# A change to a kernel

A Trainium2 kernel in raw Bass. Each change is traced through the code before it is run; then its result is given, and at the end why.

## The inputs

The reference program's inputs, by name, type and shape:

~~~text
L0_attn_x: float32 [1, 2048, 512]
L0_attn_Win: float32 [64, 512]
L0_attn_bin: float32 [64]
L0_attn_ln1_w: float32 [4, 64]
L0_attn_ln1_b: float32 [4, 64]
L0_attn_phz_re: float32 [4, 64]
L0_attn_phz_im: float32 [4, 64]
L0_attn_lc_re: float32 [4, 64]
L0_attn_lc_im: float32 [4, 64]
L0_attn_sc_lin: float32 [4, 64]
L0_attn_ln2_w: float32 [4, 64]
L0_attn_ln2_b: float32 [4, 64]
L0_attn_W1: float32 [4, 256, 64]
L0_attn_b1: float32 [4, 256]
L0_attn_W2: float32 [4, 64, 256]
L0_attn_b2: float32 [4, 64]
L0_attn_lnl_w: float32 [64]
L0_attn_lnl_b: float32 [64]
L0_attn_Wout: float32 [512, 64]
L0_attn_bout: float32 [512]
L0_ffn_codebook: float32 [8192, 8]
L0_ffn_idx_gate: int32 [1376, 64]
L0_ffn_idx_up: int32 [1376, 64]
L0_ffn_idx_down: int32 [512, 172]
~~~

## The kernel

This version passes the check below. Parts that the changes do not touch are left out, as marked.

~~~python
from contextlib import ExitStack
import numpy as np
import concourse.bass as bass
from concourse import mybir
F32 = mybir.dt.float32
F32R = mybir.dt.float32r
I32 = mybir.dt.int32
U16 = mybir.dt.uint16
ALU = mybir.AluOpType
ACT = mybir.ActivationFunctionType
P = 128
EPS = 1e-5
TINY = 1e-30
LN1_W, LN1_B, SC_LIN, LN2_W, LN2_B, B2, PHZ_RE, PHZ_IM, LC_RE, LC_IM, B1 = range(11)
PER_LAYER = 12
COS_C, SIN_C, DECAY, STATE0, B1P, B2C = 12, 13, 14, 15, 16, 18
LAYER_COLS = 19
def build(nc, a, out):
    L, D = a["L0_attn_ln1_w"].shape
    T, V = a["L0_attn_x"].shape[1:]
    FF = a["L0_attn_W1"].shape[1]
    CB, CS = a["L0_ffn_codebook"].shape
    INNER = a["L0_ffn_idx_gate"].shape[0]
    C = 512
    NC = T // C
    NT = T // P
    TPC = C // P
    KT = V // P
    FK = FF // P
    FULL = INNER // P
    REST = INNER - FULL * P
    TILES = FULL + 1
    JG = V // CS
    JD = P // CS
    JP = 2 * JG
    GROUPS = JP // JD
    QUADS = JP // 4
    POOLED = {k * GROUPS + 7: ahead for k, ahead in zip(
        range(3, FULL), ((3, 0), (5, 3), (6, 3), (7, 2), (8, 1), (9, 0), (9, 3)))}
    ALL_QUADS = TILES * QUADS - 4 * len(POOLED)
    LOW = 512
    LT = LOW // P
    HIGH = CB // LOW
    NL = L * PER_LAYER
    LNL_W, LNL_B, BIN, ROWS = NL, NL + 1, NL + 2, NL + 3
    ITEMS = L * NC
    WRING = 19
    BCS = 4
    RING = 3
    SUB = 32
    CHOSEN = 5
    BURST = 4
    AT_QUAD, AT_SUMS = 2, 3
    FIRST_STEP = 5
    EARLY = 8
    PAIRED = 10
    SLOTS = ITEMS + 6
    AHEAD_QUADS = EARLY + PAIRED + SLOTS
    SHARES = (7, 5)
    TURN_DOWN = (4, 3)
    TURN_LAST = 20
    FIRST_DOWN = 13
    def shares_of(k):
        return SHARES[0] if k == FULL - 1 else SHARES[k % 2]
    def last_of(k):
        return NC + 1 if k % 2 and k < FULL - 1 else NC
    def turn_slot(k):
        return TURN_LAST if k == FULL - 1 else TURN_DOWN[k % 2]
    def quads_in(t):
        first = EARLY + t + min(t, PAIRED)
        return range(first, first + (2 if t < PAIRED else 1))
    def cand_of(quad):
        first = EARLY + PAIRED + ITEMS
        return quad % 3 if quad < first else (quad - first) % 2 if quad < AHEAD_QUADS else (quad - AHEAD_QUADS) % 3
    def cand_freed_by(quad):
        return max((q for q in range(quad) if cand_of(q) == cand_of(quad)), default=-1)
    def quads_of(k):
        first = AHEAD_QUADS
        for n in range(k + 1):
            ring = WRING + GROUPS * n
            most = min(ALL_QUADS, 4 * (ring - sum(p < ring for p in POOLED)))
            left = FULL - n
            count = min(most - first, -(-(ALL_QUADS - first) // left))
            if n == k:
                return range(first, first + count)
            first += count
    def gathers_at(quad):
        for k in range(1, FULL - 1, 2):
            if quad in quads_of(k)[FIRST_DOWN:]:
                return AT_SUMS
        return AT_QUAD
    def group_of(quad):
        group = quad // 4
        for pooled in sorted(POOLED):
            group += group >= pooled
        return group
    def width(quad):
        return P if group_of(quad) // GROUPS < FULL else REST
    def pooled_by(quad):
        before = group_of(quad) - 1
        return before if before in POOLED else None
    x_in = a["L0_attn_x"][0].rearrange("(t p) v -> p t v", p=P)
    y_out = out[0].rearrange("(t p) v -> p t v", p=P)
    ctx = ExitStack()
    setup_ctx = ExitStack()
    attn_ctx = ExitStack()
    parts = nc.dram_tensor("index_parts", (FULL, QUADS, 2, 4, P), U16).ap()
    parts_rest = nc.dram_tensor("index_parts_rest", (QUADS, 2, 4, REST), U16).ap()
    with ctx:
        def sb(name, shape, dt=F32, where=ctx):
            return where.enter_context(nc.sbuf_tensor(name, shape, dt))
        def sem(name):
            return ctx.enter_context(nc.semaphore(name))
        bank = [ctx.enter_context(nc.psum_tensor(f"bank{i}", [P, 512], F32)) for i in range(5)]
        cand = [ctx.enter_context(nc.psum_tensor(f"cand{i}", [P, 512], F32)) for i in range(3)]
        turned_x1 = (bank[2], cand[2])
        x = sb("x", [P, NT, V])
        ident = sb("ident", [P, P])
        stage_down = [sb(f"stage_down{b}", [P, KT, P]) for b in range(RING)]
        idx_down = sb("idx_down", [P, KT, INNER // CS], I32)
        mv = sb("mv", [P, NT, 2])
        rstd = sb("rstd", [P, NT])
        shift = sb("shift", [P, NT])
        eps = sb("eps", [P, 1])
        book = [sb(f"book{p}", [P, LT, CS * HIGH], F32R) for p in range(2)]
        adder = sb("adder", [P, 2 * SUB - CS])
        low_of = sb("low_of", [P, LT])
        high_of = sb("high_of", [P, 1])
        one_hot = [sb(f"one_hot{b}", [P, LT, 4 * P], F32R) for b in range(2)]
        chosen = [sb(f"chosen{b}", [P, 4 * P]) for b in range(CHOSEN)]
        bc = [sb(f"bc{b}", [P, 2 * 4 * P], U16) for b in range(BCS)]
        w = [sb(f"w{g}", [P, 2, P], F32R) for g in range(WRING)]
        stage_gate = sb("stage_gate", [P, P])
        idx_gate = sb("idx_gate", [P, len(POOLED), JD], I32)
        with setup_ctx, attn_ctx:
            def st(name, shape, dt=F32):
                return sb(name, shape, dt, setup_ctx)
            def at(name, shape, dt=F32):
                return sb(name, shape, dt, attn_ctx)
            xt = [st(f"xt{b}", [P, KT, C]) for b in range(2)]
            idx_high = st("idx_high", [P, TILES, JP])
            idx_low = st("idx_low", [P, TILES, JP])
            book_in = st("book_in", [P, HIGH, LT, CS])
            iota_low = st("iota_low", [P, LT], I32)
            iota_m = st("iota_m", [P, 1], I32)
# ... lines 146 to 183 left out
        for c in range(NC):
            x1t_hi.append(sb(f"x1t_hi{c}", [P, KT, C], F32R))
            x1t_lo.append(sb(f"x1t_lo{c}", [P, KT, C], F32R))
        act_hi = sb("act_hi", [P, 2, T], F32R)
        act_lo = sb("act_lo", [P, 2, T], F32R)
        wd = [sb(f"wd{b}", [P, 2, V], F32R) for b in range(2)]
        prod = sb("prod", [P, 2, C])
        act_rest = [b[:, :, :].rearrange("p q n -> p (q n)") for b in one_hot]
        wd_rest = x1t_hi[0][:, 0:2, :]
        def act_of(k):
            return (act_hi[:, k % 2, :], act_lo[:, k % 2, :]) if k < FULL else act_rest
        def wd_of(k):
            return wd[k % 2] if k < FULL else wd_rest
        sem_names = """consts_made masks_made iotas_made eps_made means_made centre_made
            first_index_in index_in index_down_in index_gate_in idx_cleared first_split idx_split rows_in x_in0 x_in1 x_in2 x_in3 w_in bout_in book_in
            parts_turned parts_kept parts_out0 parts_out1 parts_out2 turned_x x_kept turned_w w_kept rows_turned cols_made sums_made b1_made bout_sum bout_made
            h_sum h_begun phase_sqrt phase_tanh q_made mag_made link layer_made book_made
            sq1_made var1 rs1_made normed1 silu_made turned_back scanned damped rotated state_kept mixed h_mid
            sq2_made var2 rs2_made normed2 spread ff_made ff_back h_made hn_made
            attn_out x_added stats_made aggregated rstd_made shift_made x1_made x1_turned x1_hi x1_lo
            bc_in0 bc_in1 bc_in2 bc_in3 one_hot_made candidates chosen_made summed picked_hi picked_lo
            gate_in down_in0 down_in1 down_in2 turned_down w_hi w_lo gate_made up_made gate_silu product act_hi_made act_lo_made
            down_made down_added out_normed stored""".split()
        s = {n: sem(n) for n in sem_names}
        ROW_DMAS = 10 + FK + 3
        block = ctx.enter_context(nc.Block())
        @block.sync
        def _(sp):
            ig, iu = a["L0_ffn_idx_gate"], a["L0_ffn_idx_up"]
            idn = a["L0_ffn_idx_down"].rearrange("(q p) j -> p q j", p=P)
            last = FULL * P
            def spread_parts(quad):
                n, slot = divmod(4 * group_of(quad) + quad % 4, QUADS)
                nw = width(quad)
                sp.wait_ge(s[f"parts_out{n % 3}"], 32 * (n // 3 + 1))
                if quad >= BCS:
                    sp.wait_ge(s["chosen_made"], quad - BCS + 1)
                whole = parts[n] if n < FULL else parts_rest
                src = whole[slot:slot + 1].rearrange("o m j p -> o (m j p)").to_broadcast([P, 8 * nw])
                sp.dma_start(bc[quad % BCS][:, 0:8 * nw], src).then_inc(s[f"bc_in{quad % BCS}"], 16)
            def parts_out(k):
                sp.wait_ge(s["parts_kept"], k + 1)
                whole, nw = (parts[k], P) if k < FULL else (parts_rest, REST)
                for m in range(2):
                    sp.dma_start(whole[:, m, :, :], parts_t[k % 3][:, m, 0:nw]).then_inc(s[f"parts_out{k % 3}"], 16)
            sp.dma_start(raw[:, 0, 0:JG], iu[0:P, :]).then_inc(s["first_index_in"], 16)
            sp.dma_start(raw[:, 0, JG:JP], ig[0:P, :]).then_inc(s["first_index_in"], 16)
# ... lines 231 to 253 left out
            for n, group in enumerate(POOLED):
                tile, g = divmod(group, GROUPS)
                sp.dma_start(idx_gate[:, n, :], ig[tile * P:(tile + 1) * P, (g - KT) * JD:(g - KT + 1) * JD]).then_inc(s["index_gate_in"], 16)
            for quad in range(BCS, EARLY - 1):
                spread_parts(quad)
# ... lines 259 to 270 left out
        def _(pool):
            pool.memset(ident[:, :], 0.0).then_inc(s["consts_made"], 1)
            pool.memset(perm[:, :], 0.0).then_inc(s["consts_made"], 1)
            pool.wait_ge(s["consts_made"], 2)
# ... lines 275 to 279 left out
            pool.affine_select(out=perm[:, :], in_=perm[:, :], compare_op=ALU.not_equal, fill=1.0, base=D,
                               pattern=[[-1, P]], channel_multiplier=1).then_inc(s["masks_made"], 1)
            pool.memset(adder[:, :], 0.0).then_inc(s["consts_made"], 1)
            pool.wait_ge(s["consts_made"], 3)
            block8 = adder[:, SUB - CS:SUB]
# ... lines 285 to 288 left out
            pool.affine_select(out=block8, in_=block8, compare_op=ALU.is_ge, fill=0.0, base=0,
                               pattern=[[-HIGH, CS]], channel_multiplier=1).then_inc(s["masks_made"], 1)
            pool.wait_ge(s["masks_made"], 4)
            pool.affine_select(out=block8, in_=block8, compare_op=ALU.is_ge, fill=0.0, base=HIGH - 1,
                               pattern=[[HIGH, CS]], channel_multiplier=-1).then_inc(s["masks_made"], 1)
            pool.wait_ge(s["index_down_in"], 16)
            steps = iter([quad for quad in range(AHEAD_QUADS + FIRST_STEP, ALL_QUADS) for n in range(gathers_at(quad))])
            begun_at = [None]
            def in_step():
                quad = next(steps)
                if quad != begun_at[0]:
                    pool.wait_ge(s["candidates"], quad + 1)
                begun_at[0] = quad
            def gather_gate(n, group):
                if n == 0:
                    pool.wait_ge(s["index_gate_in"], 16 * len(POOLED))
                else:
                    pool.wait_ge(s["summed"], list(POOLED)[n - 1] + 1)
                for j in range(JD):
                    if n:
# ... lines 309 to 314 left out
            def gather_down(k, q):
# ... lines 316 to 326 left out
                if k < RING and q == KT - 1:
                    pool.wait_ge(s[f"down_in{k}"], 16 * KT * columns)
            for k in range(TILES):
                for q in range(KT):
# ... lines 331 to 337 left out
        def _(act):
            def load_x(c):
                act.dma_start(x[:, c * TPC:(c + 1) * TPC, :], x_in[:, c * TPC:(c + 1) * TPC, :]).then_inc(s[f"x_in{c}"], 16)
# ... lines 341 to 348 left out
            def root(dst, src):
                return act.activation(dst, src, ACT.Abs_reciprocal_sqrt, bias=eps[0:dst.shape[0], :])
            def keep_parts(k, src):
                act.wait_ge(s["parts_turned"], k + 1)
                if k >= 3:
                    act.wait_ge(s[f"parts_out{k % 3}"], 32 * (k // 3))
                act.activation(parts_t[k % 3][:, :, :], src[0:JP, 0:2 * P].rearrange("j (m p) -> j m p", m=2), ACT.Copy
                               ).then_inc(s["parts_kept"], 1)
            def keep_x(t, src):
                act.wait_ge(s["turned_x"], t + 1)
                c = t // TPC
                if c >= 2:
                    act.wait_ge(s["h_sum"], c - 1)
                act.activation(xt[c % 2][:, :, (t % TPC) * P:(t % TPC + 1) * P], src[:, :].rearrange("p (k n) -> p k n", k=KT), ACT.Copy
                               ).then_inc(s["x_kept"], 1)
            def keep_w(n, dst, src):
                act.wait_ge(s["turned_w"], n)
                act.activation(dst, src, ACT.Copy).then_inc(s["w_kept"], 1)
            def keep_h(c, src):
                act.wait_ge(s["h_sum"], c + 1)
                act.activation(h[:, c * C:(c + 1) * C], src[:, :], ACT.Identity, bias=last_cols[:, 3:4]).then_inc(s["h_begun"], 1)
            def keep_picked(group):
                tile, g = divmod(group, GROUPS)
                nw = P if tile < FULL else REST
                act.wait_ge(s["summed"], group + 1)
                if group >= WRING:
                    act.wait_ge(s["up_made"], NC * ((group - WRING) // GROUPS + 1))
                act.activation(w[group % WRING][:, 0, 0:nw], bank[3 + group % 2][:, 0:nw], ACT.Copy).then_inc(s["picked_hi"], 1)
            def square1(i):
                if i < NC:
                    act.wait_ge(s["h_begun"], i + 1)
                else:
                    act.wait_ge(s["h_made"], i - NC + 1)
                if i:
                    act.wait_ge(s["var1"], i)
                c = i % NC
                act.activation(sq1, h[:, c * C:(c + 1) * C], ACT.Square).then_inc(s["sq1_made"], 1)
            keep_parts(0, bank[0])
            keep_x(0, bank[1])
            keep_x(1, bank[2])
            keep_x(2, bank[0])
            keep_x(3, bank[1])
            keep_w(1, w1t[:, 0:2, :].rearrange("p l f -> p (l f)"), bank[2][:, 0:2 * P])
# ... lines 392 to 417 left out
            def normalize(t, shifted, signal):
                act.wait_ge(s["shift_made"], shifted)
                act.activation(x[:, t, :], x[:, t, :], ACT.Identity, bias=shift[:, t:t + 1], scale=rstd[:, t:t + 1]).then_inc(s[signal], 1)
            def keep_x1(t):
                act.wait_ge(s["x1_turned"], t + 1)
                act.activation(x1t_hi[t // TPC][:, :, (t % TPC) * P:(t % TPC + 1) * P],
                               turned_x1[t % 2][:, :].rearrange("p (k n) -> p k n", k=KT), ACT.Copy).then_inc(s["x1_hi"], 1)
            kept = 1
            for t in range(SLOTS):
# ... lines 427 to 478 left out
            def down_hi(k, n):
                act.wait_ge(s["turned_down"], k + 1)
                act.activation(wd_of(k)[0:n, 0, :], bank[2][0:n, :], ACT.Copy).then_inc(s["w_hi"], 1)
            def silu(k, n, c):
                done = NC * k + c
                act.wait_ge(s["gate_made"], done + 1)
                if done >= 2:
                    act.wait_ge(s["act_lo_made"], done - 1)
                act.activation(prod[0:n, c % 2, :], bank[0][0:n, :], ACT.Silu).then_inc(s["gate_silu"], 1)
            def product_hi(k, n, c):
                act.wait_ge(s["product"], NC * k + c + 1)
                act.activation(act_of(k)[0][0:n, c * C:(c + 1) * C], prod[0:n, c % 2, :], ACT.Copy).then_inc(s["act_hi_made"], 1)
            for k in range(FULL):
                shares = shares_of(k)
                quads = quads_of(k)
                for slot, quad in enumerate(quads):
                    if quad % 4 == 0:
                        keep_picked(group_of(quad - 1))
                    if quad % 4 == 3 and pooled_by(quad):
                        keep_picked(pooled_by(quad))
                    c, share = divmod(slot, shares)
                    if c < NC and share == shares // 2:
                        silu(k, P, c)
                    if 1 <= c < last_of(k) and share == 1:
                        product_hi(k, P, c - 1)
                    if slot == turn_slot(k):
                        down_hi(k, P)
                if k % 2 == 0:
                    product_hi(k, P, NC - 1)
            keep_picked(TILES * GROUPS - 1)
            product_hi(FULL - 1, P, NC - 1)
            def out_roots(tiles, n, measured):
                act.wait_ge(s["aggregated"], NT + measured)
                tiles = slice(tiles, tiles + n)
                root(rstd[:, tiles], mv[:, tiles, 1:2].rearrange("p t o -> p (t o)")).then_inc(s["rstd_made"], 1)
            def out_chunk(c):
                out_roots(c * TPC, TPC, (c + 1) * TPC)
                for t in range(c * TPC, (c + 1) * TPC):
                    normalize(t, NT + c + 1, "out_normed")
# ... lines 518 to 530 left out
        def _(pe):
            def mm(dst, lhs, rhs, start=True, stop=True):
                return pe.matmul(dst, lhs, rhs, start=start, stop=stop)
            def exact3(dst, wt, v, start, stop):
                mm(dst, wt[0], v[0], start, False)
                mm(dst, wt[0], v[1], False, False)
                return mm(dst, wt[1], v[0], False, stop)
            def turn_parts(k, dst):
                for m, part in enumerate((idx_low, idx_high)):
                    done = pe.transpose(dst[0:JP, m * P:(m + 1) * P], part[:, k, :], ident[:, :])
                done.then_inc(s["parts_turned"], 1)
            def turn_x(t, dst):
                if t % TPC == 0:
                    pe.wait_ge(s[f"x_in{t // TPC}"], 16)
                for k in range(KT):
                    done = pe.transpose(dst[:, k * P:(k + 1) * P], x[:, t, k * P:(k + 1) * P], ident[:, :])
                done.then_inc(s["turned_x"], 1)
            def h_in(c, dst):
                pe.wait_ge(s["x_kept"], (c + 1) * TPC)
                for k in range(KT):
                    done = mm(dst[:, :], wint[:, k, :], xt[c % 2][:, k, :], k == 0, k == KT - 1)
                done.then_inc(s["h_sum"], 1)
            def candidates(quad):
                nw = 4 * width(quad)
                pe.wait_ge(s["one_hot_made"], quad + 1)
                if cand_freed_by(quad) >= 0:
                    pe.wait_ge(s["chosen_made"], cand_freed_by(quad) + 1)
                if quad == AHEAD_QUADS + 2:
                    pe.wait_ge(s["x1_lo"], NT)
                for m in range(2):
                    for q in range(LT):
                        done = mm(cand[cand_of(quad)][:, 0:nw], book[m][:, q, :], one_hot[quad % 2][:, q, 0:nw],
                                  m == 0 and q == 0, m == 1 and q == LT - 1)
                done.then_inc(s["candidates"], 1)
            def add_up(quad):
                group = group_of(quad)
                if quad % 4 < 3:
                    return
                nw = width(quad)
                pe.wait_ge(s["chosen_made"], quad + 1)
                if group >= 2:
                    pe.wait_ge(s["picked_lo"], group - 1)
                for n in range(4):
                    for jj in range(4):
                        done = mm(bank[3 + group % 2][jj * SUB:(jj + 1) * SUB, 0:nw], adder[:, SUB - CS - CS * n:2 * SUB - CS - CS * n],
                                  chosen[(quad - 3 + n) % CHOSEN][:, jj * nw:(jj + 1) * nw], n == 0, n == 3)
                done.then_inc(s["summed"], 1)
            def turn_gate(group):
                pe.wait_ge(s["gate_in"], 16 * JD * (list(POOLED).index(group) + 1))
                pe.wait_ge(s["picked_lo"], group - 1)
                pe.transpose(bank[3 + group % 2][:, 0:P], stage_gate[:, :], ident[:, :]).then_inc(s["summed"], 1)
            pe.wait_ge(s["masks_made"], 1)
            pe.wait_ge(s["first_split"], 1)
            turn_parts(0, bank[0])
            turn_x(0, bank[1])
            turn_x(1, bank[2])
            pe.wait_ge(s["parts_kept"], 1)
            turn_x(2, bank[0])
            pe.wait_ge(s["x_kept"], 1)
            turn_x(3, bank[1])
            pe.wait_ge(s["w_in"], 64)
            for half, (dst, free) in enumerate(((bank[2], 2), (bank[0], 3))):
                pe.wait_ge(s["x_kept"], free)
                for n in range(4):
                    done = mm(dst[n % FK * D:(n % FK + 1) * D, n // FK * P:(n // FK + 1) * P], w1_in[:, half * 4 + n, :], ident[:, :])
                done.then_inc(s["turned_w"], 1)
            pe.wait_ge(s["centre_made"], 1)
            pe.wait_ge(s["x_kept"], 4)
            for n in range(4):
                done = mm(bank[1][:, n * P:(n + 1) * P], w2_in[:, n // FK, (n % FK) * P:(n % FK + 1) * P], centre[0:D, :])
            done.then_inc(s["turned_w"], 1)
            pe.wait_ge(s["w_kept"], 1)
            for n in range(4, 8):
                done = mm(bank[2][:, (n - 4) * P:(n - 3) * P], w2_in[:, n // FK, (n % FK) * P:(n % FK + 1) * P], centre[0:D, :])
            done.then_inc(s["turned_w"], 1)
            pe.wait_ge(s["w_kept"], 2)
            for k in range(KT):
                done = mm(bank[0][:, k * P:(k + 1) * P], win_in[:, k * P:(k + 1) * P], centre[0:D, :])
            done.then_inc(s["turned_w"], 1)
            pe.wait_ge(s["w_kept"], 3)
            for k in range(KT):
                done = pe.transpose(bank[1][0:D, k * P:(k + 1) * P], wout_in[:, k, :], ident[:, :])
            done.then_inc(s["turned_w"], 1)
            pe.wait_ge(s["rows_in"], 16 * ROW_DMAS)
            pe.wait_ge(s["w_kept"], 4)
            pe.transpose(bank[2][:, 0:ROWS], rows[:, :], ident[0:ROWS, 0:ROWS]).then_inc(s["rows_turned"], 1)
            pe.wait_ge(s["cols_made"], 1)
            pe.wait_ge(s["w_kept"], 5)
# ... lines 619 to 621 left out
            for l in range(L):
                mm(bank[0][:, 8 + l:9 + l], centre[0:D, :], cols[0:D, l, B2:B2 + 1])
            mm(bank[0][:, 12:13], centre[0:D, :], last_cols[0:D, 2:3]).then_inc(s["sums_made"], 1)
            pe.wait_ge(s["w_kept"], 6)
            mm(bank[1][0:1, :], last_cols[0:D, 1:2], woutt[0:D, :]).then_inc(s["bout_sum"], 1)
            pe.wait_ge(s["b1_made"], 1)
            h_in(0, bank[2])
# ... lines 629 to 679 left out
            def turn_x1(tile):
                pe.wait_ge(s["x1_made"], tile + 1)
                if tile >= 2:
                    pe.wait_ge(s["x1_lo"], tile - 1)
                elif tile:
                    pe.wait_ge(s["chosen_made"], cand_freed_by(AHEAD_QUADS + 2) + 1)
                else:
                    pe.wait_ge(s["ff_made"], ITEMS)
                for k in range(KT):
                    done = pe.transpose(turned_x1[tile % 2][:, k * P:(k + 1) * P], x[:, tile, k * P:(k + 1) * P], ident[:, :])
                done.then_inc(s["x1_turned"], 1)
            def project(tile):
                c = tile // TPC
                pe.wait_ge(s["hn_made"], c + 1)
                if tile >= 2:
                    pe.wait_ge(s["x_added"], tile - 1)
                pe.wait_ge(s["h_made"], min(ITEMS, ITEMS - 1 + c))
                pe.wait_ge(s["ff_made"], ITEMS)
                pe.wait_ge(s["rs1_made"], min(ITEMS + NC, ITEMS + c + 2))
                mm(bank[tile % 2][:, :], hn[c % 2][:, (tile % TPC) * P:(tile % TPC + 1) * P], woutt[:, :]).then_inc(s["attn_out"], 1)
            for t in range(SLOTS):
                quad, *second = quads_in(t)
                if t < ITEMS and t % NC:
                    pe.wait_ge(s["scanned"], t)
                    if t >= 3:
                        pe.wait_ge(s["ff_made"], t - 2)
                    mm(bank[2][:, 0:1], turn[:, t // NC, :], g[:, C - 1:C]).then_inc(s["rotated"], 1)
                if 0 <= t - 1 < ITEMS:
                    pe.wait_ge(s["damped"], t)
                    if t >= 4:
                        pe.wait_ge(s["h_made"], t - 3)
                    mm(bank[0][:, :], mix[:, (t - 1) // NC, :], d).then_inc(s["mixed"], 1)
                if t < ITEMS + NC:
                    pe.wait_ge(s["sq1_made"], t + 1)
                    if t >= 3:
                        pe.wait_ge(s["ff_made"], min(ITEMS, t - 2))
                    if t >= ITEMS + 2:
                        pe.wait_ge(s["x_added"], (t - ITEMS - 1) * TPC)
                    mm(bank[1][:, :], mean_p[:, :], sq1).then_inc(s["var1"], 1)
                if 0 <= t - 2 < ITEMS:
                    pe.wait_ge(s["sq2_made"], t - 1)
                    if t < ITEMS and t % NC:
                        pe.wait_ge(s["state_kept"], t // NC * (NC - 1) + t % NC)
                    if t >= 3:
                        pe.wait_ge(s["ff_made"], t - 2)
                    mm(bank[2][:, :], mean_p[:, :], sq2[t % 2]).then_inc(s["var2"], 1)
                if 0 <= t - ITEMS - 2 < NC:
                    for n in range(2):
# ... lines 728 to 738 left out
                if 0 <= t - 2 < ITEMS:
# ... lines 740 to 742 left out
                    for k in range(FK):
                        half = slice(k * D, (k + 1) * D)
                        done = mm(bank[1 + k][:, :], w1t[half, (t - 2) // NC, :], g2[half, :])
                    done.then_inc(s["spread"], 1)
                if 0 <= t - ITEMS - 2 < NC:
# ... lines 748 to 752 left out
                for quad in second:
                    candidates(quad)
                    add_up(quad - 1)
            def turn_down(k, n):
                if k % 2 or k == FULL:
                    pe.wait_ge(s["w_lo"], k)
                elif k:
                    pe.wait_ge(s["down_added"], NT * (k // 2))
                else:
                    pe.wait_ge(s["x1_lo"], NT)
                pe.wait_ge(s[f"down_in{k % RING}"], 16 * KT * (k // RING * JD + n // CS))
                for q in range(KT):
                    done = pe.transpose(bank[2][0:n, q * P:(q + 1) * P], stage_down[k % RING][:, q, 0:n], ident[:, :])
                done.then_inc(s["turned_down"], 1)
            def hidden(k, n, c, share, shares):
                done = NC * k + c
                count = 2 * KT * 3
                for m in range(share * count // shares, (share + 1) * count // shares):
                    is_up, (q, part) = m // (KT * 3), divmod(m % (KT * 3), 3)
                    first, last = m % (KT * 3) == 0, m % (KT * 3) == KT * 3 - 1
                    wt = w[(k * GROUPS + (q if is_up else KT + q)) % WRING]
                    dst, made, seen = (1, "up_made", "product") if is_up else (0, "gate_made", "gate_silu")
                    if m == 0 and c == 0:
                        pe.wait_ge(s["picked_lo"], (k + 1) * GROUPS)
                    if m == 0 and k == 0:
                        pe.wait_ge(s["x1_lo"], (c + 1) * TPC)
                    if first and done:
                        pe.wait_ge(s[seen], done)
                    if first and not done:
                        pe.wait_ge(s["x_added"], NT)
                    now = mm(bank[dst][0:n, :], wt[:, part // 2, 0:n], (x1t_hi, x1t_lo, x1t_hi)[part][c][:, q, :], first, last)
                    if last:
                        now.then_inc(s[made], 1)
            def down(k, tiles, t, banks):
                i = (k - 1) // 2
                if t == 0:
                    pe.wait_ge(s["w_lo"], k + 1)
                if t % TPC == 0:
                    pe.wait_ge(s["act_hi_made"], NC * k + t // TPC + 1)
                    pe.wait_ge(s["act_lo_made"], NC * k + t // TPC + 1)
                if t >= len(banks):
                    pe.wait_ge(s["down_added"], NT * i + t + 1 - len(banks))
                tok = slice(t * P, (t + 1) * P)
                for m, tile in enumerate(tiles):
                    n = P if tile < FULL else REST
                    hi, lo = act_of(tile)
                    done = exact3(banks[t % len(banks)], (hi[0:n, tok], lo[0:n, tok]),
                                  (wd_of(tile)[0:n, 0, :], wd_of(tile)[0:n, 1, :]), m == 0, m == len(tiles) - 1)
                done.then_inc(s["down_made"], 1)
            for k in range(FULL):
                shares = shares_of(k)
                quads = quads_of(k)
                for slot in range(len(quads) + 1):
                    if slot < len(quads):
                        candidates(quads[slot])
                        add_up(quads[slot] - 1)
                        if quads[slot] % 4 == 2 and pooled_by(quads[slot]):
                            turn_gate(pooled_by(quads[slot]))
                    if 1 <= slot <= NC * shares:
                        c, share = divmod(slot - 1, shares)
                        hidden(k, P, c, share, shares)
                    if slot == turn_slot(k):
                        turn_down(k, P)
                    if k % 2 and k < FULL - 1 and 0 <= slot - FIRST_DOWN < NT:
                        down(k, (k - 1, k), slot - FIRST_DOWN, (bank[2][:, :],))
            add_up(ALL_QUADS - 1)
            for c in range(NC + 1):
                if c < NC:
                    hidden(FULL, REST, c, 0, 1)
                if c == 0:
                    turn_down(FULL, REST)
                else:
                    for t in range((c - 1) * TPC, c * TPC):
                        down(FULL, (FULL - 2, FULL - 1, FULL), t, (bank[2][:, :], cand[0][:, :], cand[1][:, :], cand[2][:, :]))
        @block.vector
        def _(v):
            chained = [0]
            def link(ins):
                chained[0] += 1
                ins.then_inc(s["link"], 1)
                v.wait_ge(s["link"], chained[0])
            def tt(o, x0, x1, op):
                return v.tensor_tensor(o, x0, x1, op)
            def by_quad(buf, k0, k1):
                return buf[:, k0:k1, :].rearrange("p k (g q j) -> p (k g) q j", q=4, j=4)
            def strided(buf, k0, k1):
                return buf[:, k0:k1, :].rearrange("p k (g j q) -> p (k g) q j", q=4, j=4)
            def one_hots(quad):
                nw = 4 * width(quad)
                v.wait_ge(s[f"bc_in{quad % BCS}"], 16 * (quad // BCS + 1))
                if quad >= 2:
                    v.wait_ge(s["candidates"], quad - 1)
                for q in range(LT):
                    done = v.tensor_scalar(one_hot[quad % 2][:, q, 0:nw], bc[quad % BCS][:, 0:nw], low_of[:, q:q + 1], None,
                                           ALU.is_equal)
                done.then_inc(s["one_hot_made"], 1)
            def keep_rest(group):
                nw = P if group // GROUPS < FULL else REST
                place = w[group % WRING]
                v.wait_ge(s["picked_hi"], group + 1)
                tt(place[:, 1, 0:nw], bank[3 + group % 2][:, 0:nw], place[:, 0, 0:nw].bitcast(F32), ALU.subtract
                   ).then_inc(s["picked_lo"], 1)
            def choose(quad):
                nw = 4 * width(quad)
                v.wait_ge(s["candidates"], quad + 1)
                if quad >= CHOSEN:
                    v.wait_ge(s["summed"], group_of(quad - CHOSEN) + 1)
                v.scalar_tensor_tensor(chosen[quad % CHOSEN][:, 0:nw], bc[quad % BCS][:, nw:2 * nw], high_of[:, 0:1], cand[cand_of(quad)][:, 0:nw],
                                       ALU.is_equal, ALU.mult).then_inc(s["chosen_made"], 1)
                if quad % 4 == 2 and quad > 4:
                    keep_rest(group_of(quad - 4))
                if quad % 4 == 3 and pooled_by(quad):
                    keep_rest(pooled_by(quad))
            v.memset(raw[REST:P, FULL, :], 0).then_inc(s["idx_cleared"], 1)
            v.memset(eps[:, :], EPS).then_inc(s["eps_made"], 1)
            v.memset(mean_p[:, :], 1.0 / P).then_inc(s["means_made"], 1)
# ... lines 869 to 880 left out
            v.wait_ge(s["iotas_made"], 2)
            v.scalar_tensor_tensor(centre[:, :], ident[:, :], -1.0 / D, perm[:, :], ALU.add, ALU.add).then_inc(s["centre_made"], 1)
            v.tensor_copy(low_of[:, :], iota_low[:, :])
            link(v.tensor_scalar(iota_m[:, :], iota_m[:, :], HIGH - 1, None, ALU.bitwise_and))
# ... lines 885 to 890 left out
            S = [small[:, n, :] for n in range(12)]
# ... lines 892 to 913 left out
            for q in range(LT):
                link(v.tensor_copy(book[0][:, q, :].rearrange("p (e h) -> p h e", e=CS), book_in[:, :, q, :]))
                tt(book[1][:, q, :].rearrange("p (e h) -> p h e", e=CS), book_in[:, :, q, :],
                   book[0][:, q, :].rearrange("p (e h) -> p h e", e=CS).bitcast(F32), ALU.subtract).then_inc(s["book_made"], 1)
            one_hots(0)
            v.wait_ge(s["bout_sum"], 1)
# ... lines 920 to 924 left out
            def unit(k, x0, y0):
                tt(S[0], x0, x0, ALU.mult)
                link(tt(S[1], y0, y0, ALU.mult))
                link(tt(S[4], S[0], S[1], ALU.add))
                link(v.tensor_scalar(S[0], S[4], -0.5, 1.5, ALU.mult, ALU.add))
                tt(cosp[:, :, k], x0, S[0], ALU.mult)
                link(tt(sinp[:, :, k], y0, S[0], ALU.mult))
# ... lines 932 to 997 left out
            def measure(t, n):
                stats = (stats_in if n < NT else stats_out)[:, t, :]
                v.bn_stats(stats, x[:, t, :]).then_inc(s["stats_made"], 1)
                v.wait_ge(s["stats_made"], n + 1)
                v.bn_aggr(mv[:, t, :], stats).then_inc(s["aggregated"], 1)
            def make_shift(first, n, roots):
                v.wait_ge(s["rstd_made"], roots)
                tiles = slice(first, first + n)
                v.scalar_tensor_tensor(shift[:, tiles], mv[:, tiles, 0:1].rearrange("p t o -> p (t o)"), -1.0, rstd[:, tiles],
                                       ALU.mult, ALU.mult).then_inc(s["shift_made"], 1)
            def keep_lo(t):
                v.wait_ge(s["x1_hi"], t + 1)
                tok = slice((t % TPC) * P, (t % TPC + 1) * P)
                tt(x1t_lo[t // TPC][:, :, tok], turned_x1[t % 2][:, :].rearrange("p (k n) -> p k n", k=KT),
                   x1t_hi[t // TPC][:, :, tok].bitcast(F32), ALU.subtract).then_inc(s["x1_lo"], 1)
            for t in range(SLOTS):
                quad, *second = quads_in(t)
# ... lines 1015 to 1090 left out
                for quad in second:
                    choose(quad)
            def down_lo(k, n):
                v.wait_ge(s["w_hi"], k + 1)
                tt(wd_of(k)[0:n, 1, :], bank[2][0:n, :], wd_of(k)[0:n, 0, :].bitcast(F32), ALU.subtract).then_inc(s["w_lo"], 1)
            def product(k, n, c):
                v.wait_ge(s["up_made"], NC * k + c + 1)
                v.wait_ge(s["gate_silu"], NC * k + c + 1)
                pc = prod[0:n, c % 2, :]
                tt(pc, pc, bank[1][0:n, :], ALU.mult).then_inc(s["product"], 1)
            def product_lo(k, n, c):
                v.wait_ge(s["act_hi_made"], NC * k + c + 1)
                tok = slice(c * C, (c + 1) * C)
                tt(act_of(k)[1][0:n, tok], prod[0:n, c % 2, :], act_of(k)[0][0:n, tok].bitcast(F32), ALU.subtract
                   ).then_inc(s["act_lo_made"], 1)
            def add_down(i, t, banks):
                v.wait_ge(s["down_made"], NT * i + t + 1)
                tt(x[:, t, :], x[:, t, :], banks[t % len(banks)], ALU.add).then_inc(s["down_added"], 1)
            for k in range(FULL):
                shares = shares_of(k)
                quads = quads_of(k)
                for slot, quad in enumerate(quads):
                    if slot == 0 and k % 2:
                        product(k - 1, P, NC - 1)
                    if quad + 1 < ALL_QUADS:
                        one_hots(quad + 1)
                    if slot == 0 and k % 2:
                        product_lo(k - 1, P, NC - 1)
                    if slot == turn_slot(k) + 1:
                        down_lo(k, P)
                    if k % 2 and k < FULL - 1 and 0 <= slot - 1 - FIRST_DOWN < NT:
                        add_down(k // 2, slot - 1 - FIRST_DOWN, (bank[2][:, :],))
                    choose(quad)
                    c, share = divmod(slot, shares)
                    if 1 <= c < last_of(k) and share == 1:
                        product(k, P, c - 1)
                    if 1 <= c < last_of(k) and share == 2:
                        product_lo(k, P, c - 1)
                if k % 2 and k < FULL - 1:
                    for t in range(len(quads) - 1 - FIRST_DOWN, NT):
                        add_down(k // 2, t, (bank[2][:, :],))
            product(FULL - 1, P, NC - 1)
            keep_rest(TILES * GROUPS - 1)
            product_lo(FULL - 1, P, NC - 1)
            last_pair = FULL // 2 - 1
            for c in range(NC + 1):
                if c < NC:
                    product(FULL, REST, c)
                    product_lo(FULL, REST, c)
                if c == 0:
                    down_lo(FULL, REST)
                if c >= 2:
                    make_shift((c - 2) * TPC, TPC, NT + c - 1)
                if c:
                    for t in range((c - 1) * TPC, c * TPC):
                        add_down(last_pair, t, (bank[2][:, :], cand[0][:, :], cand[1][:, :], cand[2][:, :]))
                        v.wait_ge(s["down_added"], NT * last_pair + t + 1)
                        measure(t, NT + t)
# ... lines 1149 to 1151 left out
_INS = ["L0_attn_x", "L0_attn_Win", "L0_attn_bin", "L0_attn_ln1_w", "L0_attn_ln1_b", "L0_attn_phz_re", "L0_attn_phz_im",
# ... lines 1153 to 1155 left out
def kernel(**inputs):
# ... lines 1157 to 1160 left out
    for name in _INS:
        array = np.ascontiguousarray(inputs[name])
        arrays[f"in_{name}"] = array
        args[name] = nc.dram_tensor(f"in_{name}", array.shape, mybir.dt.from_np(array.dtype), kind="ExternalInput").ap()
    shape = inputs["L0_attn_x"].shape
    out = nc.dram_tensor("out_x", shape, F32, kind="ExternalOutput").ap()
# ... lines 1167 to 1170 left out
~~~

## The check

Each version is built for the chip and then run in the instruction-level simulator with its race detector on. The run must end, and the outputs must be finite and agree with the reference within bounds. A version can fail by a data race, a semaphore race, a deadlock, NaN or inf, wrong values, a read of memory that it has not written, or a refusal by the build. The simulator fills memory that was never written with NaN and refuses most reads of bytes that still belong to an earlier tile.

## Change 1, to the kernel above

~~~diff
--- before.py
+++ after.py
@@ -44,8 +44,8 @@
     NL = L * PER_LAYER
     LNL_W, LNL_B, BIN, ROWS = NL, NL + 1, NL + 2, NL + 3
     ITEMS = L * NC
-    WRING = 19
-    BCS = 4
+    WRING = 17
+    BCS = 5
     RING = 3
     SUB = 32
     CHOSEN = 5
@@ -114,6 +114,9 @@
         bank = [ctx.enter_context(nc.psum_tensor(f"bank{i}", [P, 512], F32)) for i in range(5)]
         cand = [ctx.enter_context(nc.psum_tensor(f"cand{i}", [P, 512], F32)) for i in range(3)]
         turned_x1 = (bank[2], cand[2])
+        down_banks = (bank[2][:, :], bank[4][:, :])
+        def sums_of(group):
+            return bank[3][:, group % 2 * P:(group % 2 + 1) * P]
         x = sb("x", [P, NT, V])
         ident = sb("ident", [P, P])
         stage_down = [sb(f"stage_down{b}", [P, KT, P]) for b in range(RING)]
@@ -201,7 +204,7 @@
             sq1_made var1 rs1_made normed1 silu_made turned_back scanned damped rotated state_kept mixed h_mid
             sq2_made var2 rs2_made normed2 spread ff_made ff_back h_made hn_made
             attn_out x_added stats_made aggregated rstd_made shift_made x1_made x1_turned x1_hi x1_lo
-            bc_in0 bc_in1 bc_in2 bc_in3 one_hot_made candidates chosen_made summed picked_hi picked_lo
+            bc_in0 bc_in1 bc_in2 bc_in3 bc_in4 one_hot_made candidates chosen_made summed picked_hi picked_lo
             gate_in down_in0 down_in1 down_in2 turned_down w_hi w_lo gate_made up_made gate_silu product act_hi_made act_lo_made
             down_made down_added out_normed stored""".split()
         s = {n: sem(n) for n in sem_names}
@@ -373,7 +376,7 @@
                 act.wait_ge(s["summed"], group + 1)
                 if group >= WRING:
                     act.wait_ge(s["up_made"], NC * ((group - WRING) // GROUPS + 1))
-                act.activation(w[group % WRING][:, 0, 0:nw], bank[3 + group % 2][:, 0:nw], ACT.Copy).then_inc(s["picked_hi"], 1)
+                act.activation(w[group % WRING][:, 0, 0:nw], sums_of(group)[:, 0:nw], ACT.Copy).then_inc(s["picked_hi"], 1)
             def square1(i):
                 if i < NC:
                     act.wait_ge(s["h_begun"], i + 1)
@@ -492,8 +495,8 @@
                 shares = shares_of(k)
                 quads = quads_of(k)
                 for slot, quad in enumerate(quads):
-                    if quad % 4 == 0:
-                        keep_picked(group_of(quad - 1))
+                    if quad % 4 == 1:
+                        keep_picked(group_of(quad - 2))
                     if quad % 4 == 3 and pooled_by(quad):
                         keep_picked(pooled_by(quad))
                     c, share = divmod(slot, shares)
@@ -572,13 +575,13 @@
                     pe.wait_ge(s["picked_lo"], group - 1)
                 for n in range(4):
                     for jj in range(4):
-                        done = mm(bank[3 + group % 2][jj * SUB:(jj + 1) * SUB, 0:nw], adder[:, SUB - CS - CS * n:2 * SUB - CS - CS * n],
+                        done = mm(sums_of(group)[jj * SUB:(jj + 1) * SUB, 0:nw], adder[:, SUB - CS - CS * n:2 * SUB - CS - CS * n],
                                   chosen[(quad - 3 + n) % CHOSEN][:, jj * nw:(jj + 1) * nw], n == 0, n == 3)
                 done.then_inc(s["summed"], 1)
             def turn_gate(group):
                 pe.wait_ge(s["gate_in"], 16 * JD * (list(POOLED).index(group) + 1))
                 pe.wait_ge(s["picked_lo"], group - 1)
-                pe.transpose(bank[3 + group % 2][:, 0:P], stage_gate[:, :], ident[:, :]).then_inc(s["summed"], 1)
+                pe.transpose(sums_of(group), stage_gate[:, :], ident[:, :]).then_inc(s["summed"], 1)
             pe.wait_ge(s["masks_made"], 1)
             pe.wait_ge(s["first_split"], 1)
             turn_parts(0, bank[0])
@@ -772,8 +775,8 @@
                     first, last = m % (KT * 3) == 0, m % (KT * 3) == KT * 3 - 1
                     wt = w[(k * GROUPS + (q if is_up else KT + q)) % WRING]
                     dst, made, seen = (1, "up_made", "product") if is_up else (0, "gate_made", "gate_silu")
-                    if m == 0 and c == 0:
-                        pe.wait_ge(s["picked_lo"], (k + 1) * GROUPS)
+                    if c == 0 and part == 0:
+                        pe.wait_ge(s["picked_lo"], k * GROUPS + KT + q + 1 if not is_up else (k + 1) * GROUPS)
                     if m == 0 and k == 0:
                         pe.wait_ge(s["x1_lo"], (c + 1) * TPC)
                     if first and done:
@@ -805,7 +808,8 @@
                 for slot in range(len(quads) + 1):
                     if slot < len(quads):
                         candidates(quads[slot])
-                        add_up(quads[slot] - 1)
+                        if quads[slot] > AHEAD_QUADS:
+                            add_up(quads[slot] - 2)
                         if quads[slot] % 4 == 2 and pooled_by(quads[slot]):
                             turn_gate(pooled_by(quads[slot]))
                     if 1 <= slot <= NC * shares:
@@ -814,7 +818,7 @@
                     if slot == turn_slot(k):
                         turn_down(k, P)
                     if k % 2 and k < FULL - 1 and 0 <= slot - FIRST_DOWN < NT:
-                        down(k, (k - 1, k), slot - FIRST_DOWN, (bank[2][:, :],))
+                        down(k, (k - 1, k), slot - FIRST_DOWN, down_banks)
             add_up(ALL_QUADS - 1)
             for c in range(NC + 1):
                 if c < NC:
@@ -850,7 +854,7 @@
                 nw = P if group // GROUPS < FULL else REST
                 place = w[group % WRING]
                 v.wait_ge(s["picked_hi"], group + 1)
-                tt(place[:, 1, 0:nw], bank[3 + group % 2][:, 0:nw], place[:, 0, 0:nw].bitcast(F32), ALU.subtract
+                tt(place[:, 1, 0:nw], sums_of(group)[:, 0:nw], place[:, 0, 0:nw].bitcast(F32), ALU.subtract
                    ).then_inc(s["picked_lo"], 1)
             def choose(quad):
                 nw = 4 * width(quad)
@@ -1119,8 +1123,9 @@
                     if slot == turn_slot(k) + 1:
                         down_lo(k, P)
                     if k % 2 and k < FULL - 1 and 0 <= slot - 1 - FIRST_DOWN < NT:
-                        add_down(k // 2, slot - 1 - FIRST_DOWN, (bank[2][:, :],))
-                    choose(quad)
+                        add_down(k // 2, slot - 1 - FIRST_DOWN, down_banks)
+                    if quad > AHEAD_QUADS:
+                        choose(quad - 1)
                     c, share = divmod(slot, shares)
                     if 1 <= c < last_of(k) and share == 1:
                         product(k, P, c - 1)
@@ -1128,7 +1133,8 @@
                         product_lo(k, P, c - 1)
                 if k % 2 and k < FULL - 1:
                     for t in range(len(quads) - 1 - FIRST_DOWN, NT):
-                        add_down(k // 2, t, (bank[2][:, :],))
+                        add_down(k // 2, t, down_banks)
+            choose(ALL_QUADS - 1)
             product(FULL - 1, P, NC - 1)
             keep_rest(TILES * GROUPS - 1)
             product_lo(FULL - 1, P, NC - 1)
~~~

### Trace

1. The diff, hunk by hunk.
   - `WRING` 19 to 17 and `BCS` 4 to 5: the `w` and `bc` rings, and `quads_of`.
   - `down_banks` is bank 2 and bank 4. `sums_of(group)` is bank 3, columns 0:128 or 128:256.
   - A semaphore `bc_in4` is added.
   - `keep_picked` reads `sums_of`, and in the main loop it moves from quad%4==0 to quad%4==1.
   - `add_up` and `turn_gate` write `sums_of`.
   - `hidden` waits on `picked_lo` per q at c==0.
   - The main-loop `add_up` lags by 2 quads. `down` uses two banks.
   - `keep_rest` reads `sums_of`, `choose` lags by one quad with a final `choose(ALL_QUADS - 1)`, and `add_down` uses two banks.

2. Sizes. The code implies KT=4, GROUPS=8, QUADS=32, CS=8, JD=16, NC=4, NT=16 and FULL=10. ALL_QUADS is 11*32-28=324. The ahead phase ends at 8+10+22=40. Two `w` buffers fewer save 2*1024 B per partition. One more `bc` buffer adds 8*128*2=2048 B. The sum is unchanged.

3. Do the tile loops still have enough slots? `quads_of` by hand:
   - k=0: ring 17, most 68, count min(28,29)=28, quads 40..67.
   - k=1: 68..96. k=2: 97..125. k=3: 126..154. k=4: 155..183 (29 each).
   - k=5: 184..211 (28). k=6..9: 28 each, ending at 323.

   Even k needs NC*7=28 hidden slots, 1..28, and `range(len(quads) + 1)` gives 0..28. Odd k needs down slots 13..28, which 28 quads also give. DVE adds t=0..13 in the loop and t=14,15 after it. All 324 quads are covered.

4. The `w` ring. The last group that fits tile k's quads is 16+8k. `keep_picked` waits for `up_made` >= NC*((8k-1)//8+1)=NC*k, already issued before tile k. Group 87 waits for 36, the end of tile 8, whose group 70 held slot 2. No wait asks for the future.

5. Boundary of the lags. The ahead phase ends with `candidates(39)` and `add_up(38)`, and the old loop began with `add_up(39)` and `choose(40)`. Now quad 40 skips both, and quad 41 does `add_up(39)`, `choose(40)` and `keep_picked(group_of(39))`=9. At the end `add_up(321)` is the last in the loop. The omitted 322 has 322%4==2 and would return, and `add_up(323)` follows. `choose(323)` follows the DVE loop. Nothing is lost or doubled.

6. Does the lag close a cycle? PE `candidates(q)` needs `chosen_made` >= q-2, set at DVE slot q-2, and `one_hot_made` >= q+1, set at slot q-1. `add_up(q-2)` needs `choose(q-2)`, at DVE slot q-1. `choose(q)` with q%4==1 needs the sum that ends at quad q-2, issued at PE slot q, while `choose(q)` stands at DVE slot q+1. Quad 43 waits for `choose(40)`, at DVE slot 41. No cycle.

7. Hidden waits. Gate weights are groups 8k+4+q and the new wait is 8k+5+q, exactly that group; up waits for 8k+8.
   - k=2: group 23 is kept by `choose(98)`, DVE slot 2. PE first asks for 24 at m=9, slot 3.
   - k=3: group 31 is turned at quad 126, slot 0. ACT keeps it at quad 127, DVE after `choose(127)` in slot 2, and PE asks for 32 at m=9, slot 3.
   - ACT `silu` of slot 2 waits for that gate, but ACT's `keep_picked(31)` is in slot 1.
   - k=4: group 39 is kept at quad 156, DVE slot 1.

   Each wait is met by earlier work.

8. The `bc` ring. `spread_parts(quad)` waits for `chosen_made` >= quad-4, so quad-5 has been used by both `one_hots` and `choose`. `one_hots(quad+1)` at DVE slot quad needs a spread that waits for `choose(quad-4)`, done long before. The name `bc_in4` exists, so `f"bc_in{quad % BCS}"` resolves. The first spreads lie in lines left out; the printed continuation starts at `range(BCS, EARLY - 1)`.

9. Pool gathers. `steps` has 279*2+62=620 entries; the AT_SUMS count stays 62 (16+16+15+15). Boundaries move earlier by one quad at most, so steps do not come later. By the printed `POOLED` pairs, group 39's gather ends near step 192, quad 132, against its turn at quad 154. Group 79's ends near step 528, quad 277, against 294. `gather_gate` and `gather_down` are partly left out.

10. `down_banks`. For t>=2 PE waits `down_added` >= 16i+t-1, so add_down(t-2), the last reader of that bank, is done. t=0 follows `w_lo` >= k+1, which closes bank 2 after `down_lo`. Bank 4 no longer holds sums. `turn_down` for even k from 2 to 8 waits for NT*(k//2), so bank 2 is drained. `product_lo` for c=2 stands at DVE slot 17, before t=8 at slot 21.

11. Bank 3 shared by two groups, ordinary case. `add_up` of group g+1 waits for `choose(4g+7)`. DVE issues `keep_rest(g)` after `choose(4g+6)`, so before it, and `keep_rest(g)` waits for `picked_hi` >= g+1. The Trainium skill's VectorE page states that the next op does not start until the pipe empties, absent special non-held cases, and its PSUM page calls these queues strict FIFO. The reads precede the new writes.

12. Bank 3, pooled case. `turn_gate(31)` at quad 126 waits `picked_lo` >= 30, groups 0..29. Group 30 was summed at quad 125 in columns 0:128. ACT reads it at slot 125 and DVE only after `choose(126)`. The transpose writes columns 128:256. The bytes are disjoint, but no semaphore keeps PE off bank 3 during those reads. Likewise `add_up` of group 32 waits for `choose(127)` and `picked_lo` >= 31, while `keep_rest(31)` is issued after `choose(127)`. The Trainium skill's PSUM page says different columns of one bank and quadrant still collide, and asks for guarding by bank.

13. Do they meet in time? PE reaches `turn_gate` right after `candidates(126)`. DVE then runs the four ops of `one_hots(128)` and `choose(126)` before `keep_rest(30)`, so the short transpose is normally over. ACT's copy of group 30 has a hidden share and eight 512-column matmuls as margin. `add_up` of group 32 follows `candidates(129)`, eight matmuls that start after `one_hots(129)`, while DVE needs only `choose(127)` and `keep_rest(31)`. Overlap is allowed by the waits but not expected in the simulated times. Byte ranges stay ordered: group 32 reuses group 30's half behind `picked_lo` >= 31, and group 33 reuses 31's half behind >= 32.

14. PSUM flags. `start` in one half clears bits of the whole bank on the quadrants it writes, but the other half's four-matmul groups are closed, since PE finishes each in program order. No sum is lost.

15. Weighing. The slot counts, rings, lags and waits all close. The riskiest access is `turn_gate`'s write to bank 3 beside `keep_rest` of the group before; only its disjoint columns and the work between separate them. If the check orders whole banks, B follows at group 31; if it takes bytes or actual overlap, the version should pass. The forecast is a pass, with B as the main risk.

Verdict before the run: it passes the check (chance of passing: 64 in 100).

### Result

The version failed with a data race.

~~~text
PsumBankConflict: PSUM bank conflict (core 0): Activation READ(bank3) and the earlier PE WRITE(bank3) both use PSUM bank 3, partitions 0-31, and nothing orders them: the earlier instruction is PE instruction #2258 and engine Activation is only synchronized with PE instructions through #2245.
Prior Instruction I-7961 :  PE Matmult wait:S[picked_lo]>=30 out=[dt.float32@bank3_set+128:[[512, 128], [1, 128]]] in=[dt.float32@ident_set:[[128, 128], [1, 128]], dt.float32@stage_gate_set:[[128, 128], [1, 128]]] start_tensor_calc=True stop_tensor_calc=True is_transpose=True tile_size=(128, 128) tile_position=(0, 0)  update:S[summed]++1
Current Instruction I-4537 : ACT Activation wait:S[up_made]>=8 out=[dt.float32r@w13_set:[[256, 128], [1, 128]]] in=[dt.float32@bank3_set:[[512, 128], [1, 128]], 0, 1, 0] func=ActivationFunctionType.Copy  update:S[picked_hi]++1
~~~

## Trying a fix

Step 12 found it: `turn_gate(31)`, PE #2258, waits only `picked_lo` >= 30 while ACT copies group 30 into `w13`. Each bank 3 writer needs `picked_lo` >= group, `add_up` included; the turn moves to quad 127, because at quad 154 `add_down` t=15 would close a cycle.

~~~diff
--- before.py
+++ after.py
@@ -572,6 +572,6 @@
                 nw = width(quad)
                 pe.wait_ge(s["chosen_made"], quad + 1)
-                if group >= 2:
-                    pe.wait_ge(s["picked_lo"], group - 1)
+                if group:
+                    pe.wait_ge(s["picked_lo"], group)
                 for n in range(4):
                     for jj in range(4):
@@ -581,5 +581,5 @@
             def turn_gate(group):
                 pe.wait_ge(s["gate_in"], 16 * JD * (list(POOLED).index(group) + 1))
-                pe.wait_ge(s["picked_lo"], group - 1)
+                pe.wait_ge(s["picked_lo"], group)
                 pe.transpose(sums_of(group), stage_gate[:, :], ident[:, :]).then_inc(s["summed"], 1)
             pe.wait_ge(s["masks_made"], 1)
@@ -811,5 +811,5 @@
                         if quads[slot] > AHEAD_QUADS:
                             add_up(quads[slot] - 2)
-                        if quads[slot] % 4 == 2 and pooled_by(quads[slot]):
+                        if quads[slot] % 4 == 3 and pooled_by(quads[slot]):
                             turn_gate(pooled_by(quads[slot]))
                     if 1 <= slot <= NC * shares:
~~~

Each writer of bank 3 now follows both readers of every earlier group. At quad 127 PE waits for `keep_rest(30)`, which needs only PE work through quad 126; `add_up(127)` at quad 129 waits for `keep_rest(31)` in DVE slot 128. Group 31 is still ready for m=9 in slot 3. The new risk is a cycle through a left-out line, or an unseen use of bank 4; both look small beside the closed conflict. Chance of passing: 85 in 100.

The patched version passed the check.

The run confirms that the three edits together pass; none was tested alone, and nothing ran on a chip. The patch cures the fault and keeps the shared bank. "Each bank 3 writer needs" is too wide for `add_up`: between ordinary neighbours `chosen_made` already orders it, so the stronger wait adds order only after a pooled group, such as group 32. Given up: the pooled transpose beside the previous group's reads, and one quad of its lead.

## Why change 1 failed

The deciding rule is in the message: one bank, same partitions, no order. The Trainium skill's PSUM page agrees that disjoint columns still collide and asks for guarding by bank.

Before the change, `bank[3 + group % 2]` put neighbouring groups in different banks, so `picked_lo` >= `group - 1` covered the last user of the bank, two groups back.

On a chip, an actual overlap would raise `PSUM_COLLISION` and mostly corrupt the read. The waits permit it; how often it would occur is not run.

The trace in hindsight. Step 12 found the place and stated that "no semaphore keeps PE off bank 3 during those reads". Step 13 then dismissed it with "Overlap is allowed by the waits but not expected in the simulated times", and step 15 made the pass depend on the check looking at bytes or actual overlap. That was assumed. The check as stated runs a race detector, and its message fails two accesses to one bank because "nothing orders them", so margins of matmuls are not evidence.

Step 12's other pair, `add_up` of group 32 beside `keep_rest(31)`, is also unordered by the waits of the failing version. The run stopped before it could report that pair. The patched version orders it with `picked_lo` >= 32. Step 11 holds for ordinary neighbours only. The slot counts of step 3 and the ring waits of step 4 hold.

To carry over. When two PSUM buffers in separate banks are merged into halves of one bank, recheck every wait that allowed one buffer to be written while the other was read, special writers such as a pooled transpose included. Where two engines access the same 32-partition quadrant of one bank, require an order through semaphores, direct or by way of other ordered work; disjoint columns or a time margin do not replace it. Before strengthening such a wait, check that the work it waits for does not stand behind later work of the waiting engine.
